# A change to a kernel

A Trainium2 kernel in raw Bass. Each change is traced through the code before it is run; then its result is given, and at the end why.

## The inputs

From the reference program:

~~~python
kernel_name = 'mk_gps_d1_gnn_r8_bf3e38'
~~~

The reference program's inputs, by name, type and shape:

~~~text
x: float32 [1250, 768]
src: int32 [21250]
dst: int32 [21250]
L0_gnn_norm_g: float32 [768]
L0_gnn_norm_b: float32 [768]
L0_gnn_W1: float32 [768, 768]
L0_gnn_a_src1: float32 [4, 192]
L0_gnn_a_dst1: float32 [4, 192]
L0_gnn_b1: float32 [768]
L0_gnn_W2: float32 [768, 192]
L0_gnn_a_src2: float32 [2, 96]
L0_gnn_a_dst2: float32 [2, 96]
L0_gnn_b2: float32 [192]
L0_gnn_Wu: float32 [960, 768]
L0_gnn_bu: float32 [768]
L0_mix_qkv_w: float32 [768, 2304]
L0_mix_qkv_b: float32 [2304]
L0_mix_proj_w: float32 [768, 768]
L0_mix_proj_b: float32 [768]
L0_mix_fc1_w: float32 [768, 3072]
L0_mix_fc1_b: float32 [3072]
L0_mix_fc2_w: float32 [3072, 768]
L0_mix_fc2_b: float32 [768]
L0_mix_ln1_w: float32 [768]
L0_mix_ln1_b: float32 [768]
L0_mix_ln2_w: float32 [768]
L0_mix_ln2_b: float32 [768]
L0_ffn_router_w: float32 [4, 768]
L0_ffn_router_b: float32 [4]
L0_ffn_w1: float32 [4, 768, 1536]
L0_ffn_b1: float32 [4, 1536]
L0_ffn_w2: float32 [4, 1536, 768]
L0_ffn_b2: float32 [4, 768]
L0_ffn_ln_g: float32 [768]
L0_ffn_ln_b: float32 [768]
~~~

## The kernel

This version passes the check below. Parts that the changes do not touch are left out, as marked.

~~~python
from contextlib import ExitStack
import concourse.bass as bass
from concourse import mybir
N = 1250
D = 768
TP = 125
NT = N // TP
CH = 418
NCH = 3
NS = CH * NCH
CHUNKS = ((0, 418), (418, 416), (834, 416))
P = 128
KT = D // P
HD2 = D // 2
E = 21250
EPAIR = 2 * TP
NEP = E // EPAIR
EW = 88
RING = 4
H1, C1 = 4, 192
H2, C2 = 2, 96
NEG = 0.2
# ... lines 23 to 31 stand in the diff
bf16 = mybir.dt.bfloat16
fp16 = mybir.dt.float16
i32 = mybir.dt.int32
u32 = mybir.dt.uint32
u16 = mybir.dt.uint16
ALU = mybir.AluOpType
ACT = mybir.ActivationFunctionType
AX = mybir.AxisListType
ds = bass.ds
class Chain:
    def __init__(self, eng, sem):
        self.eng, self.sem, self.n = eng, sem, 0
    def link(self, ins):
        ins.then_inc(self.sem, 1)
        self.n = self.n + 1
        self.eng.wait_ge(self.sem, self.n)
VROWS = [("gnn_norm_g", KT), ("gnn_norm_b", KT), ("mix_ln1_w", KT), ("mix_ln1_b", KT), ("mix_ln2_w", KT), ("mix_ln2_b", KT),
         ("mix_qkv_b", KT), ("gnn_b1", KT), ("mix_fc1_b", 4 * KT)]
VROWS2 = [("ffn_b1", EXP * 2 * KT), ("ffn_router_w", EXP * KT)]
VC = {}
_c = 0
for _name, _k in VROWS + VROWS2 + [("gnn_b2", 2), ("eps5", 1), ("eps8", 1), ("big", 1), ("tiny", 1)]:
    VC[_name] = _c
    _c += _k
NV = _c
NV1 = sum(k for _, k in VROWS)
NV2 = sum(k for _, k in VROWS2)
PG_WU, PG_W1, PG_W2, PG_WB, PG_KV, PG_Q, PG_PJ, PG_MLP = 0, 6, 12, 14, 16, 28, 34, 40
NRAW = 3
def kv_page(g, k):
    return PG_KV + KT * g + k
def up_page(group, b):
    return PG_MLP + 2 * GK * group + b
def down_page(group, k):
    return PG_MLP + 2 * GK * group + GK + k
def page_loads(i):
    return 2 if PG_KV <= i < PG_Q else 0 if i == up_page(MLP_GROUPS, 0) else 1
def page_landed(i):
    return 16 * sum(page_loads(p) for p in range(i % NRAW, i + 1, NRAW))
ALL_GROUPS = MLP_GROUPS + TOPK * EXP_GROUPS
JOBS = GK * NCH
STEPS1, STEPS = NT * H1, NT * (H1 + H2)
QJOBS = NCH * KT
QRING = 8
QLAST = 12
# ... lines 77 to 87 stand in the diff
XFIRST = 2
ROWS = 112
def x_tiles(t):
    return (t - XFIRST,) if t >= XFIRST else ()
X_LOADS = ((0, 1, 2, 3), (4, 5, 6, 7), (8, 9))
ACT_MOMENTS = 6
def ln_tiles(t):
    return {1: (0, 1, 2, 3), 3: (4, 5), 6: (6, 7, 8, 9)}.get(t, ())
def ln_group(t):
    return len([s for s in range(t + 1) if ln_tiles(s)])
def x_landed(u):
    n = [u in g for g in X_LOADS].index(True)
    return f"x_in{n}", 32 * len(X_LOADS[n])
def step_of(i):
    if i < STEPS1:
        return 1, i // H1, i % H1
    return 2, (i - STEPS1) // H2, (i - STEPS1) % H2
def every(i, first, per, job):
    if i >= first and (i - first) % per == 0 and (i - first) // per < NT:
        job((i - first) // per)
def gps_layer(nc, A, out):
    ctx = ExitStack()
    with ctx:
        sems = {}
        kept = {}
        def follow(kind, *parts):
            before = 0
            for name, n in parts:
                kept[name] = (kind, before)
                before += n
        follow("pe_once", ("e_bb", 1), ("e_tr", 1), ("v_tr", 1), ("e_row", 1), ("tb0", 1), ("tb1", 1), ("r_log", 1), ("r_gb", 1))
        follow("pe_rows", ("wt_mm", NT), ("g_mm", 2 * NT), ("kv_mm", 2 * NT), ("qg_mm", QJOBS), ("pj_mm", NT))
        follow("pe_side", ("c0_mm", 1), ("ssb_mm", 2 * NT), ("ssb2_mm", NT), ("xm_tr", NT), ("l_tr", NT), ("y_tr", NT))
        follow("pe_sums", ("e_acc", NT), ("at_o", STEPS), ("kvp", 2 * NT))
        follow("pe_back", ("at_tr", 3 * STEPS), ("q_ap", QJOBS))
        follow("pe_out", ("o1_tr", NT + 1), ("o2_tr", NT))
        follow("pe_layer", ("h2_mm", NT), ("wb_mm", NT))
        follow("dve_once", ("e_f", 1), ("e_cmm", 2), ("e_bc", 1), ("bnd", 1), ("ln_v", 1), ("ln_r", 1), ("sn", 2), ("sn2", 1), ("ma0", 1), ("na0", 1), ("sa0", 1), ("ma1", 1), ("na1", 1), ("sa1", 1), ("nl0", 1), ("nl1", 1), ("ev0", 1), ("ev1", 1),
# ... lines 126 to 139 left out
        def at(name, value):
            return sem(name), value + kept.get(name, (name, 0))[1]
# ... lines 142 to 152 left out
        md_d = dram("md_d", (NT, TP, N), fp32)
# ... lines 154 to 165 left out
        S = sb("S", [TP, NT, 8], fp32)
# ... lines 167 to 194 left out
                    size, widest = n, g
            order = [g for g in groups if g is not widest] + [widest]
            for g in order:
                tmp = ExitStack()
                for name, s, d in g:
                    made[name] = sb(name, s, d, ctx if g is widest else tmp)
                tmp.close()
            return made
        page = [P, D]
        def pages(tag, ks):
            return [(f"{tag}_{h}{k}", page, f32r) for k in ks for h in ("hi", "lo")]
        RX = area([("X_hi", [P, KT, N], f32r), ("X_lo", [P, KT, N], f32r)],
                  [(f"md{q}", [TP, N], fp32) for q in range(2)] + [(f"PT{q}", [TP, N], fp32) for q in range(2)]
                  + [("G2", [TP, NT, H2, C2 + 1], fp32), ("ssb2", [TP, H2, N], fp32), ("rr0", [TP, N], fp32), ("o1h", [P, KT, TP + 1], f32r),
                     ("o1l", [P, KT, TP + 1], f32r), ("out1_0", [TP, D], fp32), ("out1_1", [TP, D], fp32),
                     ("pr2", [TP, 4, C2], fp32)],
                  [(f"md{q}_", [TP, N], fp32) for q in range(2)] + [(f"PT{q}_", [TP, N], fp32) for q in range(2)]
                  + [("G2_", [TP, NT, H2, C2 + 1], fp32), ("ssb2_", [TP, H2, N], fp32), ("rr0_", [TP, N], fp32)],
                  [("X2", [TP, NT - EARLY, D], fp32)] + [(f"cen{q}", [TP, D], fp32) for q in range(2)])
        RT = area([("TOK", [TP, NT, D], fp32)],
                  [("G", [TP, NT, H1, C1 + 1], fp32)],
                  [(f"{k}{q}", [TP, HD2], fp32) for k in ("kx", "ke", "kt") for q in range(2)]
                  + [(f"vt{q}", [TP, 3, P + 2], fp32) for q in range(2)] + [(f"kvb{g}", [TP, 2, HD2], fp32) for g in range(2)]
                  + [(f"xs{q}", [TP, D], fp32) for q in range(2)] + [(f"ft{q}", [P, KT, TP], fp32) for q in range(2)],
                  [(f"q_{h}{q}", [P, CH], f32r) for q in range(QRING) for h in ("hi", "lo")] + [("KVf", [P, KT, P + 2], fp32)],
                  [("TK", [TP, NT, D], fp32)])
        RM = area([("iota", [TP, NS], fp16), ("D1z", [TP, TP], fp16), ("identb", [TP, TP], bf16), ("Zs", [TP, 2 * CH + TP], bf16)]
                  + [(f"S1h{q}", [TP, NS], bf16) for q in range(RING)] + [(f"D1h{q}", [TP, TP], bf16) for q in range(RING)]
                  + [("ec", [TP, 5 * EW], fp32), ("cmm", [NEP, 2, NT], fp32), ("cm2", [NEP, 2], fp32), ("bc", [NT, 8], fp32),
                     ("t0_0", [TP, NS], fp32), ("t0_1", [TP, NS], fp32)]
                  + [("ei", [NEP, 2, EPAIR], i32), ("ef", [NEP, 2, EPAIR], fp32), ("bb", [NT, 4, NEP], fp32), ("ix", [NT, 2, NEP], fp32)],
                  [("iota_", [TP, NS], fp16), ("D1z_", [TP, TP], fp16), ("identb_", [TP, TP], bf16), ("Zs_", [TP, 2 * CH + TP], bf16)]
                  + [(f"S1h{q}_", [TP, NS], bf16) for q in range(RING)] + [(f"D1h{q}_", [TP, TP], bf16) for q in range(RING)]
                  + [("ec_", [TP, 5 * EW], fp32), ("cmm_", [NEP, 2, NT], fp32), ("cm2_", [NEP, 2], fp32), ("bc_", [NT, 8], fp32),
                     ("t0_0_", [TP, NS], fp32), ("t0_1_", [TP, NS], fp32)]
                  + [(f"mds{q}", [TP, N], fp32) for q in range(2)],
                  pages("w1", range(KT)), pages("kv0", range(KT)), pages("wq", range(KT)),
# ... lines 232 to 238 stand in the diff
                   ("o2h0", [C2, H2, TP + 1], f32r), ("o2l0", [C2, H2, TP + 1], f32r), ("o2h1", [C2, H2, TP + 1], f32r),
# ... lines 240 to 246 stand in the diff
                   ("mdE", [TP, N], fp32)],
                  [("a2", [TP, 4, C2], fp32), ("w2c0", [P, 4, 2 * C1], f32r), ("w2c1", [P, 2, 2 * C1], f32r)]
                  + [(f"wb_{h}{k}", [C2, D], f32r) for k in range(H2) for h in ("hi", "lo")] + [("rr1", [TP, N], fp32)],
                  [(f"{k}{q}", [P, CH], fp32) for k in ("qe", "qr", "zb", "at") for q in range(2)]
                  + [("zr", [NHEAD, CH], fp32)] + [(f"z_{k}{q}", [NHEAD, CH], f32r) for q in range(2) for k in ("hi", "lo")]
                  + [ ("kd", [P, KT, NHEAD], fp32), ("kd_hi", [P, KT, NHEAD], f32r), ("kd_lo", [P, KT, NHEAD], f32r),
                     ("n_hi", [P, KT, P], f32r), ("n_lo", [P, KT, P], f32r)],
                  [(f"uw_{k}{u}", [P, KT, P], f32r) for u in range(3) for k in ("hi", "lo")]
                  + [(f"tr{q}", [P, CH], fp32) for q in range(3)] + [("m_e", [P, CH], fp32), ("m_n", [P, CH], fp32)],
                  [(f"x2s{q}", [TP, D], fp32) for q in range(3)] + [(f"ftx{q}", [P, KT, TP], fp32) for q in range(2)]
                  + [("pre", [P, EXP, D], fp32)],
                  [("X2e", [TP, EARLY, D], fp32), ("sq", [TP, D], fp32)])
        X_hi, X_lo, TOK, G, TK = RX["X_hi"], RX["X_lo"], RT["TOK"], RT["G"], RT["TK"]
        def page_list(area_, tag, n=KT):
            return [(area_[f"{tag}_hi{k}"], area_[f"{tag}_lo{k}"]) for k in range(n)]
# ... lines 262 to 269 stand in the diff
        X = [(X_hi[:, k, :], X_lo[:, k, :]) for k in range(KT)]
        pa = ctx.enter_context(nc.psum_tensor("pa", [P, 4, 512], fp32))
        pb = ctx.enter_context(nc.psum_tensor("pb", [P, 4, 512], fp32))
        def wide(t, s):
            return t[0:TP, 2 * s:2 * s + 2, 0:HD2]
        def w2(ap):
            return ap.rearrange("p (c n) -> p c n", c=2)
        def vcol(name, k, parts=P):
            if isinstance(k, int):
                return V[0:parts, VC[name] + k:VC[name] + k + 1]
            return V[0:parts, ds(k + VC[name], 1)]
        def rr(i):
            return sm[2] if i == 0 else (RX["rr0"], RE["rr1"])[i % 2]
        def edge_rows(L):
            return RE["mdE"] if L == 0 else RX[f"md{L % 2}"]
        def unit(n):
            return divmod(n, NT)
        def normed(t):
            return RW[f"xs{t}"] if t in (2, 3) else RT[f"xs{t % 2}"]
        def normed_in(t):
            return (f"xs_in{t}", 32) if t in (2, 3) else (f"xs_in{t % 2}", 32 * len([u for u in range(t % 2, t + 1, 2) if u not in (2, 3)]))
        def part_of(part):
            return (slice(0, (NT - 1) * TP), slice((NT - 1) * TP, N))[part]
        def both_parts(s):
            return RX["pr2"][:, 2 * s:2 * s + 2, :].rearrange("p a n -> p (a n)")
        def sums(i):
            return (pa[:, 3, :], pb[:, 0 if i < STEPS1 else 3, :])[i % 2]
        def early_sums(s):
            return pb[0:TP, s, :]
        def apply_banks(r):
            return ((pb[:, 2, :], pb[:, 3, :]), (pa[:, 0, :], pa[:, 3, :]))[r % 2]
        def project_slot(t):
            return (pb[0:TP, 0:2, 0:HD2], pa[0:TP, 1:3, 0:HD2])[t % 2]
        def q_slot(r):
            return (r - QLAST + 2) % QRING
        def edge_sums(t):
            return pb if t == 1 else pa
        def graph_slot(u):
# ... lines 308 to 320 left out
        def _(sp):
# ... lines 322 to 404 left out
            for v, name in enumerate(("gnn_a_src2", "gnn_a_dst2")):
# ... lines 406 to 413 left out
            for t in range(3):
                tile_dma(sp, RW[f"xw{t}"][:], wt_d[t], f"xw_in{t}")
# ... lines 416 to 420 left out
            for t in range(2):
                xs_load(t)
            for t in range(NT):
                if t >= NT - 2:
                    g = t - NT + 2
                    for v in range(2):
                        o = (1 + v) * D + g * HD2
                        tile_dma(sp, RT[f"kvb{g}"][:, v, :], A["mix_qkv_b"][o:o + HD2].partition_broadcast(TP), "kvb_in")
                sp.wait_ge(*at("xg_ev", t + 1))
                tile_dma(sp, xg_d[t], RW[f"xw{t % 3}"][:], f"xg_out{t % 3}")
                if 1 <= t < NT - 2:
                    sp.wait_ge(*at(f"xg_out{(t - 1) % 3}", 32 * ((t - 1) // 3 + 1)))
                    tile_dma(sp, RW[f"xw{(t - 1) % 3}"][:], wt_d[t + 2], f"xw_in{(t - 1) % 3}")
            for t in range(2, NT):
                if t >= 4:
                    xs_load(t)
                if 2 <= t < 2 + KT:
                    kv_load(1, t - 2)
            for k in range(KT):
                rows_page(PG_Q + k, A["mix_qkv_w"], k)
            for k in range(KT):
                rows_page(PG_PJ + k, A["mix_proj_w"], k)
            def tile_in(t):
                if t >= 3:
                    sp.wait_ge(*at("l_x1", t - 2))
                tile_dma(sp, RM[f"xn{t % 3}"][:], xn_d[t], f"l_in{t % 3}")
            def graph_in(t):
                tile_dma(sp, RM[f"xg{t % 3}"][:], xg_d[t], f"lg_in{t % 3}")
            fc1 = A["mix_fc1_w"].rearrange("(k p) n -> p k n", p=P)
            fc2 = A["mix_fc2_w"].rearrange("(k p) n -> k p n", p=P)
            def block_page(i, src):
                page_load(i, (raw[i % NRAW][:].rearrange("p (k n) -> p k n", k=KT), src))
            sp.wait_ge(*at("qg_mm", QJOBS))
            tile_dma(sp, RM["pb_row"][:], A["mix_proj_b"].partition_broadcast(TP), "pb_in")
            for s in range(3):
                sp.wait_ge(*at(f"xg_out{s}", 32 * len(range(s, NT, 3))))
            for t in range(3):
                tile_in(t)
            for b in range(3):
                graph_in(b)
                block_page(up_page(0, b), fc1[:, :, b * P:(b + 1) * P])
                tile_in(3 + b)
            block_page(up_page(0, 3), fc1[:, :, 3 * P:4 * P])
            for t in range(6, NT):
                tile_in(t)
            for k in range(GK):
                page_load(down_page(0, k), (raw[down_page(0, k) % NRAW][:], fc2[k]))
            for g in range(1, MLP_GROUPS):
                for b in range(GK):
                    block_page(up_page(g, b), fc1[:, :, (GK * g + b) * P:(GK * g + b + 1) * P])
                for k in range(GK):
                    page_load(down_page(g, k), (raw[down_page(g, k) % NRAW][:], fc2[GK * g + k]))
            w1e = A["ffn_w1"].rearrange("e (k p) n -> p e k n", p=P)
            w2e = A["ffn_w2"].rearrange("e (k p) n -> p e k n", p=P)
            sp.wait_ge(*at("up_mm", JOBS * MLP_GROUPS))
            sp.wait_ge(*at("h_lo", JOBS * MLP_GROUPS))
            for e in range(EXP):
                sp.dma_start(RE["pre"][:, e, :].rearrange("p (k n) -> p k n", k=KT), w1e[:, e, :, 0:P]).then_inc(sem("pre_in"), 16)
            for t in range(NT):
                sp.wait_ge(*at("dn_acc", NT * (MLP_GROUPS - 1) + t + 1))
                tile_dma(sp, x2_d[t], x2s[t % 3][:], f"x2_out{t % 3}")
            sp.wait_ge(*at("r_idx", 1))
            for e in range(TOPK):
                ei_ = sp.value_load(rti[0:1, e:e + 1], min_val=0, max_val=EXP - 1)
                for g in range(EXP_GROUPS):
                    G_ = MLP_GROUPS + EXP_GROUPS * e + g
                    for b in range(0 if e or g else 1, GK):
                        src = w1e[:, ds(ei_, 1), :, (GK * g + b) * P:(GK * g + b + 1) * P]
                        block_page(up_page(G_, b), src.rearrange("p e k n -> p (e k) n"))
                    if g == 0:
                        tile_dma(sp, RW[f"b2r{e}"][:], A["ffn_b2"][ds(ei_, 1), :].rearrange("e n -> (e n)").partition_broadcast(TP), "b2_in")
                    if e == TOPK - 1 and g == 1:
                        for v, name in enumerate(("ffn_ln_g", "ffn_ln_b")):
                            sp.wait_ge(*at("b2_add", NT * (v + 1)))
                            tile_dma(sp, RW[f"b2r{v}"][:], A[name].partition_broadcast(TP), "gb_in")
                    for k in range(GK):
                        src = w2e[:, ds(ei_, 1), GK * g + k:GK * g + k + 1, :]
                        page_load(down_page(G_, k), (raw[down_page(G_, k) % NRAW][:], src.rearrange("p e k n -> p (e k n)")))
            for q in range(3):
                sp.wait_ge(*at(f"x2_out{q}", 32 * len(range(q, NT, 3))))
            for t in range(NT):
                if t in (0, 2):
                    sp.wait_ge(*at("up_mm", up_last(GK * ALL_GROUPS - 3 + t // 2)))
# ... lines 504 to 512 left out
        def _(pe):
            def token_tile(slot, t, blocks, weights, pages_=None, between=lambda k: None):
                cols = columns(t)
                for k, ((xh_, xl_), (wh_, wl_)) in enumerate(zip(blocks, weights)):
                    if pages_ is not None and t == 0:
                        pe.wait_ge(*at("bw_split", pages_[k] + 1))
                    for n, (x_, w_) in enumerate(((xh_, wh_), (xh_, wl_), (xl_, wh_))):
# ... lines 520 to 557 left out
            def edge_counts(t):
# ... lines 559 to 563 left out
                for c in range(NCH):
# ... lines 565 to 570 left out
                with pe.Fori(0, turns[t][0]) as p:
                    for q in range(RING):
                        pe.wait_ge(*at(f"oh{q}", p + turns[t][1] + 1 if t else p + 1))
                        for c in range(NCH):
# ... lines 575 to 577 left out
                nc.tensor.matmul(acc[0:TP, NCH - 1, 0:2], RM["D1z"][:], RM["iota"][:, 0:2], start=False, stop=True,
# ... lines 579 to 620 left out
            def half_tile(n, used=0):
                c, t = unit(n)
                cols, bank = columns(t), pb[0:TP, 2 + n % 2, 0:HD2]
                for k, ((xh_, xl_), (wh_, wl_)) in enumerate(zip(X, w1)):
                    if n == 0:
                        pe.wait_ge(*at("bw_split", PG_W1 + k + 1))
                    for q, (x_, w_) in enumerate(((xh_, wh_), (xh_, wl_), (xl_, wh_))):
# ... lines 628 to 650 left out
            def weights_back(i):
                pe.wait_ge(*at("at_ex", i + 1))
                for q, (a, b) in enumerate(GROUPS):
# ... lines 654 to 658 left out
            def weights_back_part(s, part):
# ... lines 660 to 665 left out
                for q, (a, b) in enumerate(GROUPS):
# ... lines 667 to 728 left out
            def out2_back(t):
# ... lines 730 to 732 left out
                for g in range(H2):
                    last = nc.tensor.transpose(out2_bank(t)[:, g * P:g * P + TP], RW[f"out2_{t % 2}"][:, g * C2:(g + 1) * C2], ident[0:TP, 0:TP])
                last.then_inc(sem("o2_tr"), 1)
            def out2_wu(t):
# ... lines 737 to 740 left out
                for g in range(H2):
                    xh_, xl_ = RW[f"o2h{t % 2}"], RW[f"o2l{t % 2}"]
                    for n, (x_, w_) in enumerate(((xh_, wbp[g][0]), (xh_, wbp[g][1]), (xl_, wbp[g][0]))):
# ... lines 744 to 822 left out
            def q_job(r):
# ... lines 824 to 827 left out
                for kk in range(KT):
# ... lines 829 to 831 left out
                    for n, (w_, x_) in enumerate(((wh_, xh_), (wh_, xl_), (wl_, xh_))):
# ... lines 833 to 838 left out
            def q_sum(r):
# ... lines 840 to 843 left out
                for n, (w_, x_) in enumerate(((RE["kd_hi"], qh), (RE["kd_hi"], ql), (RE["kd_lo"], qh))):
                    last = nc.tensor.matmul(pa[0:NHEAD, 1 + c % 2, 0:w], w_[:, m, :], x_, start=(m == 0 and n == 0), stop=(m == KT - 1 and n == 2))
                last.then_inc(sem("q_den"), 1)
            def q_apply(r):
# ... lines 848 to 853 left out
                for n, (w_, x_) in enumerate(((RE["n_hi"], qh), (RE["n_hi"], ql), (RE["n_lo"], qh))):
                    nc.tensor.matmul(num[:, 0:w], w_[:, m, :], x_, start=(n == 0), stop=(n == 2))
                pe.wait_ge(*at("z_ok", c + 1))
                for n, z_ in enumerate((RE[f"z_hi{c % 2}"], RE[f"z_lo{c % 2}"])):
# ... lines 858 to 875 left out
            def project(t):
                pe.wait_ge(*at("att", KT * (chunk_of(t) + 1)))
                if t == 0:
                    pe.wait_ge(*at("q_e", QJOBS))
                if t == 1:
                    pe.wait_ge(*at("z_ok", NCH))
                if t >= 2:
                    pe.wait_ge(*at("l_x1", t - 1))
                token_tile(project_slot(t), t, X, wp, [PG_PJ + k for k in range(KT)]).then_inc(sem("pj_mm"), 1)
            def tile_back(t):
                pe.wait_ge(*at("l_xh", t + 1))
                if t < 2:
                    pe.wait_ge(*at("att", QJOBS - 1 + t))
                else:
                    pe.wait_ge(*at("l_ev", t - 1))
                six_transposes(*apply_banks(t), RM[f"xl{t % 2}"]).then_inc(sem("l_tr"), 1)
            for t in range(3):
                project(t)
                q_apply(QLAST + 2 * t)
                q_apply(QLAST + 2 * t + 1)
            for t in range(3, NT):
                project(t)
                for u in {3: (0, 1)}.get(t, (t - 2,)):
                    tile_back(u)
            def back_to_features(src, t):
                return six_transposes(pb[:, 2 * (t % 2), :], pb[:, 2 * (t % 2) + 1, :], src)
            def up_job(group, b, c, j):
                o, n = CHUNKS[c]
                wh_, wl_ = uw[(GK * group + b) % 3]
                pe.wait_ge(*at("bw_split", up_page(group, b) + 1))
                if j >= 4:
                    pe.wait_ge(*at("up_act", j - 3))
                for kk in range(KT):
                    for q, (w_, x_) in enumerate(((wh_, X_hi), (wh_, X_lo), (wl_, X_hi))):
                        last = nc.tensor.matmul(pb[:, j % 4, 0:n], w_[:, kk, :], x_[:, kk, o:o + n],
                                                start=(kk == 0 and q == 0), stop=(kk == KT - 1 and q == 2))
                last.then_inc(sem("up_mm"), 1)
            def down_job(group, t):
# ... lines 914 to 920 stand in the diff
                for n, (b, c) in enumerate(up_order(group)):
                    up_job(group, b, c, JOBS * group + n)
                    hook(n)
            def first_group(n):
                if n == 0:
                    tile_back(NT - 2)
# ... lines 927 to 935 stand in the diff
            group_jobs(0, first_group)
            for t in range(NT):
                down_job(0, t)
            for g in range(1, MLP_GROUPS):
                group_jobs(g)
                if g < MLP_GROUPS - 1:
                    for t in range(NT):
                        down_job(g, t)
            def norm_transposes(t):
                if t == NT - 1:
                    pe.wait_ge(*at("dn_acc", NT * MLP_GROUPS - 1))
                    pe.wait_ge(*at("y_rs", t + 1))
                    scaled_sums(pa[:, 0, :], t).then_inc(sem("y_sum"), 1)
                    router()
                pe.wait_ge(*at("y_xh", t + 1))
                if t >= 2:
                    pe.wait_ge(*at("y_ev", t - 1))
                last = back_to_features(TK[:, t, :], t)
                if t == NT - 2:
                    last = column_sums(pb[:, 2 * (t % 2) + 1, 2 * TP:], t)
                last.then_inc(sem("y_tr"), 1)
            def router():
                pe.wait_ge(*at("r_pool", 1))
                for m in range(KT):
                    o = VC["ffn_router_w"] + m
                    last = nc.tensor.matmul(pa[0:1, 0, 32:32 + EXP], pooled[:, m:m + 1], V[:, o:o + KT * (EXP - 1) + 1:KT],
                                            start=(m == 0), stop=(m == KT - 1))
                last.then_inc(sem("r_log"), 1)
            def column_sums(bank, t):
                for m in range(KT):
                    last = nc.tensor.matmul(bank[:, m:m + 1], TK[:, t, m * P:(m + 1) * P], ones[0:TP, 0:1], start=True, stop=True)
                return last
            def scaled_sums(bank, t):
                for m in range(KT):
                    nc.tensor.matmul(bank[:, m:m + 1], x2s[t % 3][:, m * P:(m + 1) * P], rs[:, 0, t:t + 1], start=(m == 0), stop=False,
                                     skip_group_check=True)
                return nc.tensor.matmul(bank[:, 0:KT], ones[0:TP, :], nm[:, t:t + 1].broadcast_to([TP, KT]), start=False, stop=True,
                                        skip_group_check=True)
            pe.wait_ge(*at("up_act", JOBS * MLP_GROUPS))
            for t in range(NT):
                down_job(MLP_GROUPS - 1, t)
# ... lines 977 to 979 left out
            def first_expert_group(n):
                if n == 1:
                    pe.wait_ge(*at("r_gates", 1))
                    nc.tensor.matmul(pa[:, 0, 8:8 + TOPK], ones_row[:], rt[0:1, 20:20 + TOPK], start=True, stop=True
# ... lines 984 to 988 left out
            for g in range(MLP_GROUPS, ALL_GROUPS):
                if g == MLP_GROUPS:
# ... lines 991 to 996 left out
        def _(pool):
            ch = Chain(pool, sem("pool_chain"))
            g_ = nc.gpsimd
            zf = RW["sm0"][0:NHEAD, 0:D].rearrange("p (m a n) -> p m a n", m=KT, a=2)
# ... lines 1001 to 1042 left out
                g_.tensor_tensor(lo, src, hi.bitcast(fp32), ALU.subtract).then_inc(sem("bw_split"), 1)
# ... lines 1044 to 1074 left out
                split_page(kv_page(1, k), kvw[1][k])
            pool.wait_ge(*at("kv_mm", NT))
            for k in range(KT):
                split_page(PG_Q + k, wq[k])
            pool.wait_ge(*at("kvf", 2))
            KVf, kd = RT["KVf"], RE["kd"]
            for m in range(KT):
                last = g_.tensor_scalar(kd[:, m, :], kdm[:, m, :], KVf[:, m, P:P + 1], None, ALU.mult)
            ch.link(last)
            ch.link(g_.tensor_copy(RE["kd_hi"][:], kd[:]))
            g_.tensor_tensor(RE["kd_lo"][:], kd[:], RE["kd_hi"][:].bitcast(fp32), ALU.subtract)
            for m in range(KT):
                last = g_.tensor_tensor(KVf[:, m, 0:P], KVf[:, m, 0:P], bdiag[:], ALU.mult)
            ch.link(last)
            ch.link(g_.tensor_copy(RE["n_hi"][:], KVf[:, :, 0:P]))
            g_.tensor_tensor(RE["n_lo"][:], KVf[:, :, 0:P], RE["n_hi"][:].bitcast(fp32), ALU.subtract).then_inc(sem("mats"), 1)
            pool.wait_ge(*at("kv_mm", 2 * NT))
            for k in range(KT):
                pool.wait_ge(*at("qg_mm", 2 * k + 5))
                split_page(PG_PJ + k, wp[k])
            def blocks_view(ap):
                return ap.rearrange("p (k n) -> p k n", k=KT)
            def up_split(group, b):
                u = GK * group + b
                if u >= 3:
                    pool.wait_ge(*at("up_mm", up_last(u - 3)))
                i = up_page(group, b)
                split(i, uw[u % 3][0][:], uw[u % 3][1][:], blocks_view(raw[i % NRAW][:]))
            def down_split(group, k):
                if group:
                    pool.wait_ge(*at("dn_mm", NT * group))
                split_page(down_page(group, k), dw[k])
            def tile_bias(t):
                pool.wait_ge(*at(f"l_in{t % 3}", 32 * (t // 3 + 1)))
                g_.tensor_tensor(RM[f"xn{t % 3}"][:], RM[f"xn{t % 3}"][:], RM["pb_row"][:], ALU.add).then_inc(sem("l_pre"), 1)
            pool.wait_ge(*at("pb_in", 32))
            for t in range(4):
                tile_bias(t)
            pool.wait_ge(*at("att", QJOBS))
            for b in range(3):
                up_split(0, b)
                tile_bias(4 + b)
            for t in range(7, NT):
                tile_bias(t)
            up_split(0, 3)
            pool.wait_ge(*at("pj_mm", NT))
            for k in range(GK):
                down_split(0, k)
            for g in range(1, ALL_GROUPS):
                if g == MLP_GROUPS:
                    for q in range(3):
                        pool.wait_ge(*at(f"x2_out{q}", 32 * len(range(q, NT, 3))))
                    pool.wait_ge(*at("y_x", NT))
                    pool.wait_ge(*at("bw_split", up_page(g, 0) + 1))
                for b in range(1 if g == MLP_GROUPS else 0, GK):
                    up_split(g, b)
                for k in range(GK):
                    down_split(g, k)
        @block.scalar
        def _(act):
            A_ = nc.scalar.activation
            ch = Chain(act, sem("act_chain"))
            for k in range(3):
                i = PG_WU + k
                act.dma_start(raw[i % NRAW][:], A["gnn_Wu"][k * P:(k + 1) * P, :]).then_inc(sem(f"bw_in{i % NRAW}"), 16)
            act.wait_ge(*at("s_in", 16))
            A_(RM["ef"][:, 0, :], RM["ei"][:, 0, :], ACT.Copy).then_inc(sem("s_f"), 1)
            act.wait_ge(*at("e_tr", 1))
            A_(RM["ec"][:, 0:4 * EW].rearrange("p (v n) -> p v n", v=4)[:, :, 0:NEP],
               pb[0:TP, 1, 0:4 * EW].rearrange("p (v n) -> p v n", v=4)[:, :, 0:NEP], ACT.Copy).then_inc(sem("e_ec"), 1)
            def page_high(i, hi, **kw):
                act.wait_ge(*at(f"bw_in{i % NRAW}", page_landed(i)))
                A_(hi[:], raw[i % NRAW][:], **kw).then_inc(sem("bw_hi"), 1)
            act.wait_ge(*at("zsel_ok", 1))
            for k in range(3):
                page_high(PG_WU + k, wu[k][0], func=ACT.Copy)
            act.wait_ge(*at("v_tr", 1))
            A_(V[:, 0:NV1], pb[:, 0, 0:NV1], ACT.Copy)
            A_(V[:, NV1:NV1 + NV2], pb[:, 0, P:P + NV2], ACT.Copy)
            A_(V[0:C2, VC["gnn_b2"]:VC["gnn_b2"] + 2], pb[0:C2, 0, 2 * P:2 * P + 2], ACT.Copy).then_inc(sem("v_cp"), 1)
            eps = {name: V[0:TP, VC[name]:VC[name] + 1] for name in ("eps5", "eps8")}
            def x_out(u):
                act.wait_ge(*at("x_tr", u + 1))
                for n, dst in enumerate((X_hi[:, :, columns(u)], RE["fx"][:])):
                    if n and u:
# ... lines 1160 to 1173 left out
            for t in range(NT):
# ... lines 1175 to 1190 left out
                A_(t0[:].rearrange("p (c n) -> p c n", c=NCH), edge_sums(t)[0:TP, 0:NCH, 0:CH], ACT.Copy).then_inc(sem("e_sb"), 1)
# ... lines 1192 to 1196 left out
                A_(mds[:], t0[:, 0:N], ACT.Relu, scale=-BIG, bias=V[0:TP, VC["big"]:VC["big"] + 1])
                A_(t0[:, 0:N], t0[:, 0:N], ACT.Ln, bias=V[0:TP, VC["tiny"]:VC["tiny"] + 1]).then_inc(sem("e_ln"), 1)
# ... lines 1199 to 1219 left out
            def scores_out(n):
                c, t = unit(n)
                act.wait_ge(*at("ssb_mm", n + 1))
                A_(RW["ssb"][:, 2 * c:2 * c + 2, columns(t)], pb[0:TP, n % 2, 0:2 * TP].rearrange("p (h n) -> p h n", h=2), ACT.Copy,
# ... lines 1224 to 1227 left out
            def above(i):
# ... lines 1229 to 1231 left out
                src = RW["ssb"][:, h, :] if layer == 1 else RX["ssb2"][:, h, :]
# ... lines 1233 to 1273 left out
            def divided(i):
# ... lines 1275 to 1280 left out
                dst = (RX if layer == 1 else RW)[f"out{layer}_{t % 2}"][:, h * n:(h + 1) * n]
# ... lines 1282 to 1304 left out
            def out2_high(t):
# ... lines 1306 to 1308 left out
                for g in range(H2):
                    last = A_(RW[f"o2h{t % 2}"][:, g, 0:TP], out2_bank(t)[:, g * P:g * P + TP], ACT.Identity, bias=vcol("gnn_b2", g, C2))
# ... lines 1311 to 1489 left out
            def up(group, func, bias):
                for n, (b, c) in enumerate(up_order(group)):
                    j = JOBS * group + n
                    w = CHUNKS[c][1]
                    act.wait_ge(*at("up_mm", j + 1))
                    if j >= 3:
                        act.wait_ge(*at("h_lo", j - 2))
                    last = A_(RE[f"tr{j % 3}"][:, 0:w], pb[:, j % 4, 0:w], ACT.Identity if func == "mish" else func, bias=bias(b))
                    if func == "mish":
                        if j >= 1:
                            act.wait_ge(*at("h_lo", j))
                        last = A_(RE["m_e"][:, 0:w], pb[:, j % 4, 0:w], ACT.Exp, bias=bias(b))
                    last.then_inc(sem("up_act"), 1)
            for g in range(MLP_GROUPS):
                up(g, ACT.Gelu, lambda b: vcol("mix_fc1_b", GK * g + b))
# ... lines 1505 to 1519 left out
            for e in range(TOPK):
                er = act.value_load(rti[0:1, e:e + 1], min_val=0, max_val=EXP - 1)
                def ups(func):
                    for g in range(EXP_GROUPS):
                        up(MLP_GROUPS + EXP_GROUPS * e + g, func, lambda b: vcol("ffn_b1", er * (2 * KT) + GK * g + b))
# ... lines 1525 to 1533 left out
            act.wait_ge(*at("up_mm", JOBS * ALL_GROUPS))
# ... lines 1535 to 1546 left out
        def _(dve):
# ... lines 1548 to 1617 left out
            def edge_table(t):
                mds = RM[f"mds{t % 2}"]
                dve.wait_ge(*at("e_ln", t + 1))
                v.tensor_tensor(mds[:], mds[:], RM[f"t0_{t % 2}"][:, 0:N], ALU.subtract).then_inc(sem("e_md"), 1)
# ... lines 1622 to 1628 left out
                                       op0=ALU.mult, op1=ALU.subtract).then_inc(sem("bw_split"), 1)
# ... lines 1630 to 1719 left out
            def masked(i):
# ... lines 1721 to 1728 left out
                src = RW["ssb"][:, h, :] if layer == 1 else RX["ssb2"][:, h, :]
# ... lines 1730 to 1779 left out
            def back_out(i):
                if i >= 2:
                    dve.wait_ge(*at("at_o", i - 1))
                for q, (a, b) in enumerate(GROUPS):
# ... lines 1784 to 1820 left out
            def out2_low(t):
                dve.wait_ge(*at("o2_hi", t + 1))
                for g in range(H2):
                    last = v.scalar_tensor_tensor(out=RW[f"o2l{t % 2}"][:, g, 0:TP], in0=out2_bank(t)[:, g * P:g * P + TP], scalar=vcol("gnn_b2", g, C2),
                                                  in1=RW[f"o2h{t % 2}"][:, g, 0:TP].bitcast(fp32), op0=ALU.add, op1=ALU.subtract)
                last.then_inc(sem("o2_lo"), 1)
            def graph_out(t):
                xw = RW[f"xw{t % 3}"]
# ... lines 1829 to 2000 left out
            def hidden(group, mish=None, hook=lambda n: None):
                for n, (b, c) in enumerate(up_order(group)):
                    j = JOBS * group + n
# ... lines 2004 to 2014 left out
                    v.tensor_copy(hb_hi[b][:, o:o + w], z).then_inc(sem("h_hi"), 1)
                    dve.wait_ge(*at("h_hi", j + 1))
                    v.tensor_tensor(hb_lo[b][:, o:o + w], z, hb_hi[b][:, o:o + w].bitcast(fp32), ALU.subtract).then_inc(sem("h_lo"), 1)
                    hook(n)
            def down(group, t, scale=None, out_=None, **kw):
                d = NT * group + t
# ... lines 2021 to 2029 left out
            for g in range(MLP_GROUPS - 1):
# ... lines 2031 to 2035 left out
            hidden(MLP_GROUPS - 1)
            for t in range(NT):
                dve.wait_ge(*at("dn_acc", NT * (MLP_GROUPS - 2) + t + 1))
                if t >= 3:
                    dve.wait_ge(*at(f"x2_out{t % 3}", 32 * (t // 3)))
                down(MLP_GROUPS - 1, t, out_=x2s[t % 3][:])
                dve.wait_ge(*at("dn_acc", NT * (MLP_GROUPS - 1) + t + 1))
                moments("y", t, x2s[t % 3][:])
                if t == NT - 1:
                    scales("y", t)
                if t >= 2:
                    split_tile(t - 2, RE[f"ftx{t % 2}"][:], "y_ev", "y_x")
                if t < NT - 1:
                    scales("y", t)
            dve.wait_ge(*at("y_ev", NT - 1))
            ch.link(v.tensor_reduce(pooled[:], psums[:, 0:NT - 1, :].rearrange("p i k -> p k i"), AX.X, ALU.add))
            ch.link(v.tensor_scalar(pooled[:], pooled[:], 1.0 / N, None, ALU.mult))
            dve.wait_ge(*at("y_sum", 1))
            v.scalar_tensor_tensor(out=pooled[:], in0=pa[:, 0, 0:KT], scalar=1.0 / N, in1=pooled[:], op0=ALU.mult, op1=ALU.add
                                   ).then_inc(sem("r_pool"), 1)
            dve.wait_ge(*at("r_log", 1))
            dve.wait_ge(*at("rb_in", 16))
            ch.link(v.tensor_tensor(rt[0:1, 0:EXP], pa[0:1, 0, 32:32 + EXP], rb[:], ALU.add))
            ch.link(v.max(rt[0:1, 8:16], rt[0:1, 0:8]))
            v.max_index(rti[0:1, 0:8], rt[0:1, 8:16], rt[0:1, 0:8]).then_inc(sem("r_idx"), 1)
            v.tensor_tensor(rt[0:1, 16:17], rt[0:1, 9:10], rt[0:1, 8:9], ALU.subtract).then_inc(sem("r_d"), 1)
            dve.wait_ge(*at("r_idx", 1))
            first = dve.value_load(rti[0:1, 0:1], min_val=0, max_val=EXP - 1)
            dve.wait_ge(*at("pre_hi", 1))
            v.scalar_tensor_tensor(out=uw[0][1][:], in0=RE["pre"][:, ds(first, 1), :].rearrange("p e (k n) -> p (e k) n", k=KT), scalar=1.0,
                                   in1=uw[0][0][:].bitcast(fp32), op0=ALU.mult, op1=ALU.subtract).then_inc(sem("bw_split"), 1)
            split_tile(NT - 2, RE["ftx0"][:], "y_ev", "y_x")
            split_tile(NT - 1, RE["ftx1"][:], "y_ev", "y_x")
            dve.wait_ge(*at("r_e", 1))
            ch.link(v.tensor_scalar(rt[0:1, 18:19], rt[0:1, 17:18], 1.0, None, ALU.add))
            ch.link(v.reciprocal(rt[0:1, 20:21], rt[0:1, 18:19]))
            v.tensor_tensor(rt[0:1, 21:22], rt[0:1, 20:21], rt[0:1, 17:18], ALU.mult).then_inc(sem("r_gates"), 1)
            dve.wait_ge(*at("r_gb", 1))
            ch.link(v.tensor_copy(gate[:, 0:TOPK], pa[:, 0, 8:8 + TOPK]))
            dve.wait_ge(*at("r_idx", 1))
            ers = [dve.value_load(rti[0:1, e:e + 1], min_val=0, max_val=EXP - 1) for e in range(TOPK)]
            def out_bias(e):
                row = RW[f"b2r{e}"]
# ... lines 2079 to 2086 stand in the diff
                                               op0=ALU.mult, op1=ALU.add).then_inc(sem("b2_add"), 1)
                return add
            def offset(t):
                dve.wait_ge(*at(f"X2_in{t // 2}", 64))
                v.tensor_tensor(X2[t], X2[t], RW["b2r1"][:], ALU.add).then_inc(sem("f_x2"), 1)
            def early_offsets(n):
                if n == JOBS - 3:
                    dve.wait_ge(*at("gb_in", 64))
                for t in {JOBS - 3: (0,), JOBS - 2: (1,), JOBS - 1: (2, 3)}.get(n, ()):
                    offset(t)
            def expert(e, mish):
                for g in range(EXP_GROUPS):
                    grp = MLP_GROUPS + EXP_GROUPS * e + g
                    hidden(grp, mish, out_bias(e) if g == 0 else early_offsets if grp == ALL_GROUPS - 1 else lambda n: None)
                    if g < EXP_GROUPS - 1 or e < TOPK - 1:
                        for t in range(NT):
                            if g == 0:
                                dve.wait_ge(*at("b2_add", NT * e + t + 1))
                            else:
                                dve.wait_ge(*at("dn_acc", NT * (grp - 1) + t + 1))
                            down(grp, t, gate[0:TP, e:e + 1])
            for e in range(TOPK):
                with dve.If(ers[e] == 2):
                    expert(e, Chain(dve, sem(f"mish{e}")))
                with dve.Else():
                    expert(e, None)
            def centred(t):
                dve.wait_ge(*at("dn_acc", NT * (ALL_GROUPS - 1) + t + 1))
                v.tensor_scalar(mv[:, t, 0:1], st[:, t, 0, 0:1], -1.0 / D, None, ALU.mult).then_inc(sem("f_mean"), 1)
                dve.wait_ge(*at("f_mean", t + 1))
                v.scalar_tensor_tensor(out=RX[f"cen{t % 2}"][:], in0=TK[:, t, :], scalar=mv[:, t, 0:1], in1=RW["b2r0"][:],
                                       op0=ALU.add, op1=ALU.mult).then_inc(sem("f_cn"), 1)
            def output(t, parts):
                dve.wait_ge(*at("f_sd", t + 1))
                v.reciprocal(rs[:, 0, t:t + 1], ve[:, 3, t:t + 1]).then_inc(sem("f_rc"), 1)
                dve.wait_ge(*at("f_rc", t + 1))
                dve.wait_ge(*at("f_cn", t + 1))
                dve.wait_ge(*at("f_x2", t + 1))
# ... lines 2125 to 2127 left out
            for t in range(NT):
                dve.wait_ge(*at("dn_acc", NT * (ALL_GROUPS - 2) + t + 1))
                down(ALL_GROUPS - 1, t, gate[0:TP, TOPK - 1:TOPK], accum_out=st[:, t, 0, 0:1])
# ... lines 2131 to 2138 left out
def kernel(**inputs):
# ... lines 2140 to 2149 left out
    out = nc.dram_tensor("out", (N, D), _mybir.dt.from_np(_np.dtype("float32")), kind="ExternalOutput").ap()
# ... lines 2151 to 2153 left out
~~~

## The check

Each version is built for the chip and then run in the instruction-level simulator with its race detector on. The run must end, and the outputs must be finite and agree with the reference within bounds. A version can fail by a data race, a semaphore race, a deadlock, NaN or inf, wrong values, a read of memory that it has not written, or a refusal by the build. The simulator fills memory that was never written with NaN and refuses most reads of bytes that still belong to an earlier tile.

## Change 1, to the kernel above

~~~diff
--- before.py
+++ after.py
@@ -23,9 +23,9 @@
 HD = 64
 NHEAD = D // HD
 EXP, TOPK = 4, 2
-GK = 4
+GK = 2
 EARLY = 4
-MLP_GROUPS, EXP_GROUPS = 6, 3
+MLP_GROUPS, EXP_GROUPS = 12, 6
 BIG = 1e30
 fp32 = mybir.dt.float32
 f32r = mybir.dt.float32r
@@ -77,11 +77,13 @@
 GROUPS = ((0, 4), (4, 8), (8, 10))
 def up_order(group):
     if group == 0:
-        return [(b, c) for c in range(NCH) for b in range(GK - 1)] + [(GK - 1, c) for c in range(NCH)]
+        return [(b, c) for c in range(NCH) for b in range(GK)]
     return [(b, c) for b in range(GK) for c in range(NCH)]
 def up_last(u):
     group, b = divmod(u, GK)
     return JOBS * group + max(n for n, (b_, c) in enumerate(up_order(group)) if b_ == b) + 1
+def hidden_of(group, c):
+    return JOBS * group + max(n for n, (b, c_) in enumerate(up_order(group)) if c_ <= c) + 1
 def chunk_of(t):
     last = (t + 1) * TP - 1
     return max(c for c, (a, n) in enumerate(CHUNKS) if a <= last)
@@ -232,7 +234,7 @@
                   [(f"xn{q}", [TP, D], fp32) for q in range(3)] + [(f"xg{q}", [TP, D], fp32) for q in range(3)]
                   + [(f"xl{q}", [TP, D], fp32) for q in range(2)] + [(f"ftl{q}", [P, KT, TP], fp32) for q in range(2)]
                   + [("pb_row", [TP, D], fp32)],
-                  [(f"h{k}{b}", [P, N], f32r) for b, k in ((0, "h"), (0, "l"), (1, "h"), (1, "l"), (2, "h"), (2, "l"), (3, "h"))])
+                  [(f"h{k}{b}", [P, N], f32r) for b in range(GK) for k in ("h", "l")])
         RW = area(pages("wu", range(KT)),
                   [(f"sm{q}", [TP, N], fp32) for q in range(3)] + [("ssb", [TP, H1, N], fp32)],
                   [(f"sm{q}_", [TP, N], fp32) for q in range(3)] + [("out2_0", [TP, H2 * C2], fp32), ("out2_1", [TP, H2 * C2], fp32),
@@ -240,7 +242,7 @@
                    ("o2l1", [C2, H2, TP + 1], f32r), ("xw0", [TP, D], fp32), ("xw1", [TP, D], fp32), ("xw2", [TP, D], fp32),
                    ("gap", [TP, 200], fp32), ("xs2", [TP, D], fp32), ("xs3", [TP, D], fp32)],
                   pages("kv1", range(KT)), pages("wp", range(KT)),
-                  [("hl3", [P, N], f32r)] + pages("dw", range(GK)) + [(f"b2r{e}", [TP, D], fp32) for e in range(TOPK)])
+                  pages("dw", range(GK)) + [(f"b2r{e}", [TP, D], fp32) for e in range(TOPK)])
         RE = area([("c0w", [P, D], fp32), ("c0", [TP, D], fp32), ("a1", [TP, 2, D], fp32), ("bu", [TP, D], fp32),
                    ("xu0", [TP, D], fp32), ("xu1", [TP, D], fp32), ("fx", [P, KT, TP], fp32), ("xu2", [TP, D], fp32)],
                   [("c0w_", [P, D], fp32), ("c0_", [TP, D], fp32), ("a1_", [TP, 2, D], fp32), ("pr", [TP, 4, C1], fp32),
@@ -262,8 +264,8 @@
         wu, w1, wq, wp, dw = (page_list(*a) for a in ((RW, "wu"), (RM, "w1"), (RM, "wq"), (RW, "wp"), (RW, "dw", GK)))
         kvw = [page_list(RM, "kv0"), page_list(RW, "kv1")]
         wbp, uw = page_list(RE, "wb", H2), page_list(RE, "uw", 3)
-        hb_hi = [RM["hh0"], RM["hh1"], RM["hh2"], RM["hh3"]]
-        hb_lo = [RM["hl0"], RM["hl1"], RM["hl2"], RW["hl3"]]
+        hb_hi = [RM[f"hh{b}"] for b in range(GK)]
+        hb_lo = [RM[f"hl{b}"] for b in range(GK)]
         sm = [RW[f"sm{q}"] for q in range(3)]
         x2s = [RE[f"x2s{q}"] for q in range(3)]
         X2 = [RE["X2e"][:, t, :] if t < EARLY else RX["X2"][:, t - EARLY, :] for t in range(NT)]
@@ -914,7 +916,7 @@
                 d = NT * group + t
                 if d >= 2:
                     pe.wait_ge(*at("dn_acc", d - 1))
-                pe.wait_ge(*at("h_lo", JOBS * group + JOBS - NCH + chunk_of(t) + 1))
+                pe.wait_ge(*at("h_lo", hidden_of(group, chunk_of(t))))
                 token_tile(wide(pa, t % 2), t, [(hb_hi[k], hb_lo[k]) for k in range(GK)], dw,
                            [down_page(group, k) for k in range(GK)]).then_inc(sem("dn_mm"), 1)
             def group_jobs(group, hook=lambda n: None):
@@ -927,9 +929,8 @@
                 if n == 1:
                     tile_back(NT - 1)
                     pe.wait_ge(*at("l_ev", NT - 1))
-                if n == 2:
                     pe.wait_ge(*at("l_x", 7))
-                if n == 5:
+                if n == 3:
                     pe.wait_ge(*at("l_x", NT))
             pe.wait_ge(*at("l_x1", NT - 1))
             pe.wait_ge(*at("l_x", 4))
@@ -2079,8 +2080,7 @@
                 def add(n):
                     if n == 1:
                         dve.wait_ge(*at("b2_in", 32 * (e + 1)))
-                    if 2 <= n < 2 + NT:
-                        t = n - 2
+                    for t in range(2 * n - 2, 2 * n) if n else ():
                         if e:
                             dve.wait_ge(*at("dn_acc", NT * (MLP_GROUPS + EXP_GROUPS - 1) + t + 1))
                         v.scalar_tensor_tensor(out=TK[:, t, :], in0=row[:], scalar=gate[0:TP, e:e + 1], in1=TK[:, t, :],
~~~

### Trace

1. The hunks, in order.
- Constants: `GK` 4 to 2, `MLP_GROUPS, EXP_GROUPS` to 12, 6. This moves `up_page`, `down_page`, `JOBS` (12 to 6), `ALL_GROUPS` (12 to 24) and counts on `bw_in*`, `bw_split`, `up_mm`, `h_lo`, `dn_mm`, `dn_acc`.
- `up_order(0)` now runs chunk by chunk over both blocks; `hidden_of` is new.
- RM: the `h` buffers shrink from seven to four. RW: `hl3` goes and `dw` has two page pairs at the start of its overlay. `hb_hi`, `hb_lo` follow.
- `down_job`: the `h_lo` wait uses `hidden_of`.
- `first_group`: `l_x` 7 after n=1, `l_x` NT after n=3.
- `out_bias`: two tiles of `TK` per hook.

2. Page numbers. `up_page(g,b)` = 40+4g+b and `down_page(g,k)` = 42+4g+k. Group 0 has up pages 40, 41 and down pages 42, 43; group 1 has 44, 45 and 46, 47. The last MLP down page is 40+44+3 = 87, and the expert page loaded elsewhere is `up_page(12, 0)` = 88. `page_loads(88)` is 0, which fits `for b in range(0 if e or g else 1, GK)`.
The general formulas are consistent. The next question is whether all callers stay inside b < 2.

3. `up_order(0)` = (0,0),(1,0),(0,1),(1,1),(0,2),(1,2). `hidden_of(0,0)` = 2, `hidden_of(0,1)` = 4, `hidden_of(0,2)` = 6. For g ≥ 1 the order is (0,0),(0,1),(0,2),(1,0),(1,1),(1,2): `hidden_of(g,0)` = 6g+4, `(g,1)` = 6g+5, `(g,2)` = 6g+6. A down job reads both blocks up to its chunk, so the `h_lo` value covers both. This wait is right.

4. `first_group`: job 2 is chunk 1, columns 418 to 833, ending in tile 6 (750 to 874); `l_x` 7 stands after n=1, before job 2. Job 4 is chunk 2 and `l_x` NT stands after n=3. Job 2 writes `pb` bank 2, which `tile_back(8)` used through `apply_banks(8)`; `l_ev` NT-1 = 9 precedes it. Closed by those three waits.

5. `out_bias`: n=1 gives t 0,1; n=5 gives 8,9. With JOBS = 6 all ten tiles are covered once and `b2_add` reaches NT(e+1). The `b2_in` wait is at n=1, before the first use. `early_offsets` at n=3,4,5 covers tiles 0 to 3. These are sound.

6. Expert first block: DVE writes `uw[0]`, and `(GK*12+0)%3` = 0. The index matches.

7. Space: RM and RW overlays lose bytes; every `h` name used exists in `range(GK)`. No new capacity demand.

8. Now the callers of group 0 with literal indices. The sync queue keeps:
`for b in range(3): ... block_page(up_page(0, b), fc1[:, :, b * P:(b + 1) * P])`, then `block_page(up_page(0, 3), ...)`, then `for k in range(GK): page_load(down_page(0, k), ...)`.
With GK=2 that loads pages 40, 41, 42, 43 with `fc1` blocks 0 to 3, then pages 42 and 43 again with `fc2[0]`, `fc2[1]`. Pages 42 and 43 are loaded twice, into `raw[0]` and `raw[1]` (42%3 = 0, 43%3 = 1), each raising `bw_in0` or `bw_in1` again. `page_landed` counts one load each.

9. Pool does the matching thing: `for b in range(3): up_split(0, b)`, later `up_split(0, 3)`, then `down_split(0, 0)` and `down_split(0, 1)`. Six splits raise `bw_split` for four page numbers. Before the MLP the count is 40, as the passing layout requires page i done at i+1. So:
- 41, 42: pages 40, 41 into `uw[0]`, `uw[1]`.
- 43: page 42 as an up block into `uw[2]`.
- 44: page 43 as an up block into `uw[0]`, after `up_last(0)` = 5 up jobs.
- 45, 46: `down_split` into `dw[0]`, `dw[1]`.

10. Does the PE wait for the right split? `down_job(0, 0)` passes `down_page(0, k)` = 42, 43, and `token_tile` waits `at("bw_split", pages_[k] + 1)`, thus 43 and 44. Count 43 is reached by `up_split(0, 2)`, and 44 by `up_split(0, 3)`. Neither says anything about `dw[0]` or `dw[1]`, which are written only by increments 45 and 46. Its other waits are `h_lo` ≥ 2 and, from d=2, `dn_acc`. Nothing orders the PE read of `dw[0]` behind the Pool write of `dw[0]`. They run on different engines, and the Trainium skill's overview says engines are independent and unsynchronized access to shared memory is a hazard. This is an unordered read and write of the same SBUF bytes. The bytes were written earlier by the `kv1`/`wp` overlay.

11. Is the raw ring unordered as well? `up_split(0, 3)` reads `raw[1]` only after `up_mm` 5. The second load of page 43 overwrites `raw[1]`. The body of `page_load` is left out; a wait keyed on the page number is the same for both loads of page 43, and the first load of 43 had to proceed before its own split. So no page-number wait can protect the first contents. Further, `down_split(0, 0)` through `split` waits on a landed count for page 42 if it follows the form of `page_high`; the first load already meets it, so the read of `raw[0]` may overlap the landing `fc2[0]` DMA. The DMA page of the Trainium skill says only the full increment means the data has landed, so an older load's count proves nothing for the newer.

12. Later groups: every `bw_split` wait from 43 on now runs two early. `up_job(1, 0)` waits 45, met by `down_split(0, 0)`, while Pool's `up_split(1, 0)` (u=2, no `up_mm` wait) rewrites `uw[2]`. It happens to hold `fc1` block 2 already, but the accesses still overlap. `up_job(1, 1)` waits 46 for `uw[0]`, again before its split at 48. The drift lasts to the end.

13. Could it stop instead? Extra loads and splits only raise counts. Pool's `up_split(0, 3)` needs `up_mm` 5; jobs 0 to 4 need `bw_split` 41 and 42, given before it, and tile biases 7 to 9 also precede it. No cycle shows in the printed lines.

14. Weighing: the group-0 literals 3 and `range(3)` on sync and Pool no longer match GK=2. The first consequences are unordered accesses on `raw[1]`/`raw[0]` and then `dw[0]`, on every schedule. Wrong sums would follow, and surplus semaphore counts could be reported as a semaphore race, but the detector should meet the data race first. The forecast is a data race.

Verdict before the run: it fails with a data race (chance of passing: 3 in 100).

### Result

The version failed with a data race.

~~~text
RaceCondition: Single-core race (core 0)
WRITE(raw0) without proper synchronization with prior op WRITE(raw0) that updates bw_in0 to 320, but this WRITE only waited on bw_in0 >= 304. Both are SDMA packets (numbered per (queue, engine) ring, over the whole run, in the order their producers registered them): prior is packets on HWDGE queue of SP (qSPDynamicHW) engines 0,1,2,3,4,5,6,7,8,9,10,11,12,13,14,15 (#293 on engine 0); current is packets on HWDGE queue of SP (qSPDynamicHW) engines 0,1,2,3,4,5,6,7,8,9,10,11,12,13,14,15 (#296 on engine 0): same ring (engine 0), but no packet from #293 up to (not including) #296 carries DMB or WB, a [cut]
Prior Instruction I-477 :  SP DMACopy wait:S[bw_split]>=40 out=[dt.float32@raw0_set:[[768, 128], [1, 768]]] in=[dt.float32@in_L0_mix_fc2_w_set:[[768, 128], [1, 768]]] queue=qSPDynamicHW mode=Copy oob_is_err=True cce_op=AluOpType.bypass single_packet=False ant_dge_precooked=True  update:S[bw_in0]+=16
Current Instruction I-483 :  SP DMACopy wait:S[bw_split]>=43 out=[dt.float32@raw0_set:[[768, 128], [128, 6], [1, 128]]] in=[dt.float32@in_L0_mix_fc1_w_set+384:[[3072, 128], [393216, 6], [1, 128]]] queue=qSPDynamicHW mode=Copy oob_is_err=True cce_op=AluOpType.bypass single_packet=False ant_dge_precooked=True  update:S[bw_in0]+=16
~~~

## Trying a fix

Steps 8, 11 and 12 found it. `fc2[0]`, the second load of page 42, raises `bw_in0` to 320; `page_landed(42)` is 304. Page 45 (`fc1` at 384) waits only on `bw_split` 43, given by the surplus `up_split(0, 2)`. The message is cut. Both queues need `GK` blocks.

~~~diff
--- before.py
+++ after.py
@@ -461,7 +461,7 @@
             for b in range(3):
                 graph_in(b)
-                block_page(up_page(0, b), fc1[:, :, b * P:(b + 1) * P])
+                if b < GK:
+                    block_page(up_page(0, b), fc1[:, :, b * P:(b + 1) * P])
                 tile_in(3 + b)
-            block_page(up_page(0, 3), fc1[:, :, 3 * P:4 * P])
             for t in range(6, NT):
                 tile_in(t)
@@ -1114,9 +1114,9 @@
             pool.wait_ge(*at("att", QJOBS))
             for b in range(3):
-                up_split(0, b)
+                if b < GK:
+                    up_split(0, b)
                 tile_bias(4 + b)
             for t in range(7, NT):
                 tile_bias(t)
-            up_split(0, 3)
             pool.wait_ge(*at("pj_mm", NT))
             for k in range(GK):
~~~

Group 0 now loads and splits pages 40 to 43 once each, so `bw_in0` reaches 304 at page 42 and `bw_split` 43 and 44 stand for `dw[0]` and `dw[1]`. All three `graph_in` and ten `tile_bias` calls remain. `down_split(0, 0)` loses the indirect wait on `up_mm`, but `pj_mm` NT covers the `wp` bytes beneath `dw`. The remaining risk is a hook or literal count in the left-out vector and scalar lines that the first fault hid. Chance of passing: 77 in 100.

The patched version passed the check.

The run confirms that one load and one split for each of pages 40 to 43 is enough; no chip ran the patched version. It cures the fault and keeps all of change 1. The surplus `up_split(0, 3)` and its `up_mm` wait go, so no needed order is given up. The bytes beneath `dw` are the first pages of `wp`, as the try says: `dw` stands at the start of its overlay, and `wp` at the start of the earlier one. Pool's wait for `pj_mm` NT covers their last use. The load hunks and the split hunks were not tested apart, and the left-out hooks that the forecast feared raised no second fault.

## Why change 1 failed

The deciding rule is on the Trainium skill's DMA page: one queue does not order the writes of two DMAs, and the full completion count of the first does. A page number can stand for that count only while each page is loaded as often as `page_loads` says and split once.

Before change 1, `GK = 4` kept up pages 40 to 43 apart from down pages 44 to 47. A chip would be harmed (not run): weights can be mixed or lost.

The trace in hindsight. The forecast was right. Steps 8 and 9 decided it, with the double loads of pages 42 and 43 and the six splits. Step 11 worked on the same ring of `raw` buffers and step 12 on the early `bw_split` counts, but neither reached the reported pair, the second load of page 42 against the load of page 45; the try's "found it" holds for the double load and the early counts only.

Step 14 is right that the accesses are unordered on every schedule, but its "Wrong sums would follow" is too strong: whether they overlap depends on timing, as step 11's "may overlap" says.

Steps 11 and 13 rested partly on the left-out bodies of `page_load` and `split`. The message settles the load wait: pages 42 and 45 wait for 40 and 43. The `dw[0]` race of step 10 and the `uw` drift of step 12 were not reported, as the first race ended the run. The patched version has no surplus split, so its counts match the page numbers again.

To carry over. When a block count that sets page numbers is changed, check every literal such as `range(3)` or `up_page(0, 3)` on each queue for pages that now coincide, and recount which split or load reaches each wait value.
